# A change to a kernel

A Trainium2 kernel in raw Bass. Each change is traced through the code before it is run; then its result is given, and at the end why.

## The inputs

From the reference program:

~~~python
kernel_name = 'mk_gps_d1_gnn_r8_6d84d8'
~~~

The reference program's inputs, by name, type and shape:

~~~text
x: float32 [6250, 256]
src: int32 [200000]
dst: int32 [200000]
L0_gnn_W: float32 [256, 256]
L0_gnn_att_src: float32 [8, 32]
L0_gnn_att_dst: float32 [8, 32]
L0_gnn_bias: float32 [256]
L0_gnn_gamma: float32 [256]
L0_gnn_beta: float32 [256]
L0_mix_t: float32 [4]
L0_mix_w_qkv: float32 [256, 384]
L0_mix_mem_kv: float32 [2, 4, 32, 4]
L0_mix_w_out: float32 [128, 256]
L0_mix_b_out: float32 [256]
L0_mix_g_out: float32 [256]
L0_mix_g_pre: float32 [256]
L0_ffn_Wr: float32 [256, 8]
L0_ffn_br: float32 [8]
L0_ffn_W1: float32 [8, 256, 512]
L0_ffn_b1: float32 [8, 512]
L0_ffn_W2: float32 [8, 512, 256]
L0_ffn_b2: float32 [8, 256]
L0_ffn_gamma: float32 [256]
L0_ffn_beta: float32 [256]
~~~

## The kernel

This version passes the check below. Parts that the changes do not touch are left out, as marked.

~~~python
from contextlib import ExitStack
import concourse.bass as bass
from concourse import mybir
ALU = mybir.AluOpType
ACT = mybir.ActivationFunctionType
F32 = mybir.dt.float32
BF16 = mybir.dt.bfloat16
F32R = mybir.dt.float32r
I32 = mybir.dt.int32
U32 = mybir.dt.uint32
X = mybir.AxisListType.X
DVE = mybir.EngineType.DVE
PE = mybir.EngineType.PE
ds = bass.ds
P = 128
N, D, E = 6250, 256, 200000
H, C = 8, 32
T = -(-N // P)
LAST = N - (T - 1) * P
SUP = 7
NS = T // SUP
ROW = H * C + H
# ... lines 23 to 26 left out
U = 4
QUADS = -(-PAIRS // (4 * U)) * U
PC = -(-(QUADS * 4 + 16) // P)
MH, MD = 4, 32
MHID = MH * MD
NMEM = 4
EX, F = 8, 512
FC = F // P
# ... lines 35 to 40 left out
def gps_layer(nc, x, src, dst, W, att_src, att_dst, gnn_bias, gnn_gamma, gnn_beta, w_qkv, mem_kv, w_out, b_out,
# ... lines 42 to 47 left out
    with top:
        top.enter_context(nc.allow_non_contiguous_dma(reason="a few hundred single words, once"))
        sb, _ = alloc(top)
        bank = [top.enter_context(nc.psum_tensor(f"bank{i}", [P, 512], F32)) for i in range(8)]
        acc = sb("acc", [P, T, ROW])
        ident = sb("ident", [P, P])
        stats = sb("stats", [P, T, 2])
        y_sum = sb("y_sum", [P, 2])
        router = sb("router", [P, 3, EX])
        with ExitStack() as attention:
# ... lines 58 to 61 left out
            ones = sa("ones", [P, P])
# ... lines 63 to 65 left out
            qkv = sa("qkv", [P, T, 3 * MHID + 1])
            with ExitStack() as projection:
# ... lines 68 to 71 left out
                mv = sp("mv", [P, 2, SUP, 2])
# ... lines 73 to 80 left out
def pair_tables(nc, dst, src, edges_dram, pair_dram, ident, iota_row, ones, ones_bf, src_idx, dst_loc, pair_tile,
# ... lines 82 to 84 left out
    with ExitStack() as ctx:
        def sb(name, shape, dt=F32):
            return ctx.enter_context(nc.sbuf_tensor("pt_" + name, shape, dt))
        def sem(name):
            return ctx.enter_context(nc.semaphore(name))
# ... lines 90 to 102 left out
        shift = sb("shift", [P, T])
# ... lines 104 to 109 left out
        tile_i = sb("tile_i", [P, PC], I32)
        tile_node = sb("tile_node", [P, PC])
        row_f = sb("row_f", [P, PC])
        row_i = sb("row_i", [P, PC], I32)
        group = sb("group", [P, PC, 2 * GE], I32)
        whole, taken, buffers = flat(acc[:]), 0, []
        for n, width in ((PC, 2 * GE), (2, QKV0 + 3 * MHID), (2, D), (4, D)):
            buffers.append(whole[:, taken:taken + n * width].rearrange("p (n w) -> p n w", n=n))
            taken += n * width
        group_f, w, att, att_w = buffers
        gp = sb("gp", [P, 2])
        bn = sb("bn", [P, SUP, 6])
        s_w, s_x = sem("s_w"), sem("s_x")
        s_iota, s_pad, s_edges, s_first = sem("s_iota"), sem("s_pad"), sem("s_edges"), sem("s_first")
        s_below, s_counts, s_row, s_group, s_table = (sem("s_below"), sem("s_counts"), sem("s_row"), sem("s_group"),
                                                      sem("s_table"))
        s_pt, s_gf, s_tr, s_idx, s_chain = sem("s_pt"), sem("s_gf"), sem("s_tr"), sem("s_idx"), sem("s_chain")
        block = ctx.enter_context(nc.Block())
        COPIES = 8
        @block.sync
        def _(sp):
            sp.dma_start(edges_dram[0:full, 0:GE], src[0:full * GE].rearrange("(r w) -> r w", w=GE)).then_inc(s_edges, 16)
            sp.dma_start(edges_dram[0:full, GE:2 * GE], dst[0:full * GE].rearrange("(r w) -> r w", w=GE)).then_inc(s_edges, 16)
            sp.dma_start(edges_dram[full:full + 1, 0:rest], src[full * GE:E].rearrange("(r w) -> r w", r=1)).then_inc(s_edges, 16)
            sp.dma_start(edges_dram[full:full + 1, GE:GE + rest], dst[full * GE:E].rearrange("(r w) -> r w", r=1)).then_inc(s_edges, 16)
# ... lines 135 to 139 left out
            sp.wait_ge(s_table, 1)
# ... lines 141 to 146 left out
        def _(act):
            act.wait_ge(s_pad, 3)
            for half, (offset, groups) in enumerate(((0, GR), (GE - 1, full))):
# ... lines 150 to 154 left out
                if offset:
                    tail_ap = dst[whole * P * GE:(whole * P + tail) * GE].rearrange("(p w) -> p w", w=GE)[:, offset:offset + 1]
                    act.dma_start(first_i[0:tail, half * PC + whole:half * PC + whole + 1], tail_ap).then_inc(s_first, 16)
                else:
                    tail_ap = dst[whole * P * GE:(whole * P + tail - 1) * GE].rearrange("(p w) -> p w", w=GE)[:, 0:1]
                    act.dma_start(first_i[0:tail - 1, whole:whole + 1], tail_ap).then_inc(s_first, 16)
                    act.dma_start(first_i[tail - 1:tail, whole:whole + 1],
                                  dst[full * GE:full * GE + 1].rearrange("(p w) -> p w", w=1)).then_inc(s_first, 16)
# ... lines 163 to 171 left out
            for c in range(PC):
# ... lines 173 to 175 left out
                nc.scalar.activation(dst_loc[:, c * P:(c + 1) * P], t[:, GE:2 * GE], ACT.Copy, scale=-1.0
                                     ).then_inc(s_idx, 1)
        @block.gpsimd
        def _(pool):
            nc.gpsimd.iota(iota_i[:], pattern=[[1, P]], base=0, channel_multiplier=0)
            nc.gpsimd.iota(part_i[:], pattern=[[0, 1]], base=0, channel_multiplier=1)
            nc.gpsimd.iota(start_i[:], pattern=[[P, T + 1]], base=0, channel_multiplier=0)
            nc.gpsimd.iota(pair_i[:], pattern=[[P, PC]], base=0, channel_multiplier=1).then_inc(s_iota, 1)
            pool.wait_ge(s_row, 1)
            pool.wait_ge(s_edges, 16 * COPIES)
            for c in range(PC):
                nc.gpsimd.indirect_dma_start(out=group[:, c, :], out_offset=None, in_=edges_dram,
                                             in_offset=bass.IndirectOffsetOnAxis(ap=row_i[:, c:c + 1], axis=0)
                                             ).then_inc(s_group, 16)
            pool.wait_ge(s_group, 16 * PC)
        @block.vector
        def _(dve):
            links = [0]
            def link(ins):
                links[0] += 1
                ins.then_inc(s_chain, 1)
                dve.wait_ge(s_chain, links[0])
# ... lines 198 to 200 left out
            nc.vector.memset(ones[:], 1.0)
# ... lines 202 to 212 left out
            nc.vector.tensor_tensor(below[:], first_f[:].unsqueeze(2).to_broadcast([P, 2 * PC, T + 1]),
                                    start_f[:].unsqueeze(1).to_broadcast([P, 2 * PC, T + 1]), ALU.is_lt
                                    ).then_inc(s_below, 1)
            dve.wait_ge(s_counts, 1)
# ... lines 217 to 228 left out
            nc.vector.tensor_copy(tile_i[:], tile_f[:]).then_inc(s_table, 1)
# ... lines 230 to 237 left out
            nc.vector.tensor_copy(row_i[:], row_f[:]).then_inc(s_row, 1)
# ... lines 239 to 243 left out
            for k in range(2):
                for a in range(2):
                    nc.vector.tensor_reduce(w[:, k, D + a * H:D + (a + 1) * H],
                                            att_w[:, 2 * k + a, :].rearrange("p (h c) -> p h c", c=C), X, ALU.add)
            for k in range(2):
                done = nc.vector.tensor_scalar(w[:, k, QKV0:], w[:, k, QKV0:], gp[:, k:k + 1], None, ALU.mult)
            link(done)
            link(nc.vector.tensor_copy(w_part[:, 0, :, :], w[:]))
            nc.vector.tensor_tensor(w_part[:, 1, :, :], w[:], w_part[:, 0, :, :].bitcast(F32), ALU.subtract)
            dve.wait_ge(s_x, 16 * 3)
            for g in range(SUP):
                done = nc.vector.bn_stats(bn[:, g, :], xin[:, 0, g, :])
            link(done)
            for g in range(SUP):
                done = nc.vector.bn_aggr(mv[:, 0, g, :], bn[:, g, :])
            dve.wait_ge(s_group, 16 * PC)
            for c in range(PC):
                nc.vector.tensor_copy(group_f[:, c, 0:GE], group[:, c, 0:GE])
                nc.vector.tensor_scalar(group_f[:, c, GE:], group[:, c, GE:], tile_node[:, c:c + 1], None,
                                        ALU.subtract).then_inc(s_gf, 1)
        @block.tensor
        def _(pe):
            pe.wait_ge(s_below, 1)
            for half in range(2):
                for c in range(PC):
                    last = nc.tensor.matmul(bank[0][:, half * (T + 1):(half + 1) * (T + 1)], ones_bf[:],
                                            below[:, half * PC + c, :], start=(c == 0), stop=(c == PC - 1))
            last.then_inc(s_counts, 1)
            for c in range(PC):
                pe.wait_ge(s_gf, c + 1)
                if c >= 4:
                    pe.wait_ge(s_idx, c - 3)
# ... lines 276 to 279 left out
def project(nc, x, w_part, beta, xin, mv, xl_dram, base_dram, acc, node_logit, qkv, ident, bank):
    with ExitStack() as ctx:
        def sb(name, shape, dt=F32):
            return ctx.enter_context(nc.sbuf_tensor("pj_" + name, shape, dt))
        def sem(name):
            return ctx.enter_context(nc.semaphore(name))
# ... lines 286 to 291 left out
        s_var, s_dev, s_squared, s_sum = (sem("pj_" + n) for n in ("var", "dev", "squared", "sum"))
        s_low, s_chain, s_xn, s_sq, s_rn, s_tp, s_xt, s_mm, s_xl, s_base, s_xls, s_fence = (
            sem(n) for n in ("s_low", "s_chain", "s_xn", "s_sq", "s_rn", "s_tp", "s_xt", "s_mm", "s_xl",
                             "s_base", "s_xls", "s_fence"))
        s_x = [sem("s_x_even"), sem("s_x_odd")]
        s_stored = [sem("s_stored_even"), sem("s_stored_odd")]
        block = ctx.enter_context(nc.Block())
        HIGH, LOW = 0, 1
# ... lines 300 to 322 left out
        def _(sp):
            for b in range(2):
                sp.sem_inc(s_stored[b], 16)
                sp.sem_inc(s_x[b], 16)
# ... lines 327 to 372 left out
            def link(ins, s=None):
                links[0] += 1
                ins.then_inc(s_chain, 1)
                dve.wait_ge(s_chain, links[0] if s is None else s * LINKS + (A0 + links[0]))
# ... lines 377 to 504 left out
def edge_phase(nc, mem_kv, w_out, b_out, g_out, xl_dram, base_dram, acc, node_logit, qkv, src_idx, dst_loc,
               pair_tile, ident, iota_row, ones, bank):
    with ExitStack() as ctx:
        def sb(name, shape, dt=F32):
            return ctx.enter_context(nc.sbuf_tensor("ed_" + name, shape, dt))
        def sem(name):
            return ctx.enter_context(nc.semaphore("e_" + name))
# ... lines 512 to 515 left out
        idx = sb("idx", [P, U * 4], I32)
        logit = sb("logit", [P, 2, 4, H])
        s_rows = [sem(f"rows{u}") for u in range(U)]
        (s_idx, s_hot, s_tr, s_hotT, s_node, s_logit, s_exp, s_scaled, s_sum, s_added, s_chain, s_fence) = (
            sem(n) for n in ("idx", "hot", "tr", "hotT", "node", "logit", "exp", "scaled", "sum", "added", "chain",
                             "fence"))
        s_apart = sem("apart")
# ... lines 523 to 525 left out
        s_lmax, s_ltp, s_lcol, s_lbc, s_bound, s_self, s_self_w = (
            sem(n) for n in ("lmax", "ltp", "lcol", "lbc", "bound", "self", "self_w"))
# ... lines 528 to 534 left out
        top_keys = sb("top_keys", [P, 4, MHID])
# ... lines 536 to 544 left out
        rden = sb("rden", [P, 1])
# ... lines 546 to 551 left out
        (s_in, s_kmax, s_ktp, s_kcol, s_kneg, s_kbc, s_kready, s_meme, s_memt, s_mem, s_side) = (
            sem(n) for n in ("in", "kmax", "ktp", "kcol", "kneg", "kbc", "kready", "meme", "memt", "mem", "side"))
        (s_kd, s_ke, s_kfree, s_ctx, s_qd, s_qe, s_qchain, s_qs, s_ctxn, s_ctxt, s_ctxT, s_mw, s_wd) = (
            sem(n) for n in ("kd", "ke", "kfree", "ctx", "qd", "qe", "qchain", "qs", "ctxn", "ctxt", "ctxT", "mw",
                             "wd"))
        (s_mq, s_mt, s_mqT, s_mo, s_mread, s_msq, s_rm, s_radd) = (
            sem(n) for n in ("mq", "mt", "mqT", "mo", "mread", "msq", "rm", "radd"))
        s_base = sem("base")
        keys = qkv[:, :, MHID:2 * MHID]
        TURNS = QUADS // U
        LINKS = 3
        TWOS = T // 2
        segments, at = [], 0
        for kind, turns in (("self loops", 1), ("last self loops", 1), ("key parts", 1), ("key maximum", 1), ("keys", NS - 1), ("last keys", 1), ("queries", NS), ("context", 1),
                            ("mix", TWOS), ("last mix", 1), ("norms", 1), ("rest", TWOS), ("last rest", 1)):
            segments.append((kind, at, turns))
            at += turns
        segments.append(("", at, TURNS - 1 - at))
        block = ctx.enter_context(nc.Block())
        def run(eng, turn):
            for kind, first, turns in segments:
                if turns == 1:
                    turn(first, kind, 0)
                else:
                    with eng.Fori(first, first + turns) as i:
# ... lines 577 to 584 left out
        def _(sp):
# ... lines 586 to 589 left out
            sp.sem_inc(s_radd, 1)
# ... lines 591 to 595 left out
            sp.dma_start(base[0:LAST, 0, :], base_dram[(T - 1) * P:N, :]).then_inc(s_base, 16)
        @block.gpsimd
        def _(pool):
# ... lines 599 to 604 left out
            pool.wait_ge(s_idx, U)
            for u in range(U):
                gather(u)
            with pool.Fori(0, TURNS - 1) as i:
                for u in range(U):
                    q = i * U + u
                    pool.wait_ge(s_sum, q * 4 + 4)
                    pool.wait_ge(s_idx, q + (U + 1))
                    pool.sem_inc(s_fence, 1)
                    gather(u)
        @block.scalar
        def _(act):
            def side(kind, j, u):
                if kind == "key maximum" and u == 2:
                    act.wait_ge(s_kneg, 1)
                    nc.scalar.activation(mem_e[:], mem[:, 0, :], ACT.Exp, bias=kcol[:, 2:3]).then_inc(s_meme, 1)
                elif kind in ("keys", "last keys") and u == 1:
                    j = j if kind == "keys" else NS - 1
                    act.wait_ge(s_kd, j + 1)
                    act.wait_ge(s_kfree, j + 1)
                    nc.scalar.activation(key_exp[:], keys[:, ds(j * SUP, SUP), :], ACT.Exp).then_inc(s_ke, 1)
                elif kind == "queries" and u == 1:
                    act.wait_ge(s_qd, j + 1)
                    q = qkv[:, ds(j * SUP, SUP), 0:MHID]
                    nc.scalar.activation(q, q, ACT.Exp).then_inc(s_qe, 1)
                elif kind in ("mix", "last mix"):
                    j, n = (j, 2) if kind == "mix" else (TWOS, 1)
                    if u == 0:
                        nc.scalar.copy(q_two[:, 0:n, :], qkv[:, ds(j * 2, n), 0:MHID]).then_inc(s_mq, 1)
                    elif u == 1:
                        act.wait_ge(s_mt, j + 1)
                        nc.scalar.copy(qT[:, 0:n * P], bank[6][:, 0:n * P]).then_inc(s_mqT, 1)
                    elif u == 3:
# ... lines 638 to 647 left out
            def copy_indices(q, u):
                nc.scalar.copy(idx[:, 4 * u:4 * u + 4],
                               src_idx[:, ds(q * 4, 4)]).then_inc(s_idx, 1)
            def copy_hotT(q, u):
                act.wait_ge(s_tr, q + 1)
                nc.scalar.copy(hotT[:, u, :], bank[2 + u % 2][:]).then_inc(s_hotT, 1)
# ... lines 654 to 657 left out
            def one_hots(q, u):
                if not (isinstance(q, int) and q == 0):
                    act.wait_ge(s_hot, q)
                for k in range(4):
                    done = nc.scalar.activation(apart[:, k, :], iota_row[:], ACT.Square,
                                                bias=dst_loc[:, ds(q * 4 + k, 1)])
                done.then_inc(s_apart, 1)
                act.wait_ge(s_apart, q + 1)
                nc.scalar.activation(hot[:, u, :, :], apart[:], ACT.Relu, bias=1.0, scale=-1.0).then_inc(s_hot, 1)
            act.sem_inc(s_mread, 1)
# ... lines 668 to 673 left out
            nc.scalar.activation(acc[:, :, D:ROW], self_z[:], ACT.Exp).then_inc(s_self_w, 1)
# ... lines 675 to 693 left out
        def _(dve):
# ... lines 695 to 697 left out
            def link(ins, i):
                links[0] += 1
                ins.then_inc(s_chain, 1)
                return i * (LINKS * U) + (LINKS + links[0])
            def then(ins):
                side_links[0] += 1
                ins.then_inc(s_side, 1)
                dve.wait_ge(s_side, side_links[0])
            SELF = [0, 4 * U, 6 * U, 8 * U, 10 * U, T]
            QUARTER = (T - 1) // 4
            def scale_self(n):
                part = acc[:, SELF[n]:SELF[n + 1], :]
                f = part[:, :, 0:D].rearrange("p t (h c) -> p t h c", c=C)
                then(V.tensor_tensor(f, f, part[:, :, D:ROW].unsqueeze(3).to_broadcast(
                    [P, SELF[n + 1] - SELF[n], H, C]), ALU.mult))
            def side(kind, j, u):
                if kind in ("self loops", "last self loops"):
                    if u % 2 == 0:
                        scale_self(1 + u // 2 + (2 if kind == "last self loops" else 0))
                elif kind == "key parts":
                    part = keys[:, u * QUARTER:(u + 1) * QUARTER, :]
                    then(V.tensor_reduce(top_keys[:, u, :], part.rearrange("p t d -> p d t"), X, ALU.max))
                elif kind == "key maximum":
                    if u == 0:
                        then(V.tensor_reduce(top_key[:], top_keys[:].rearrange("p t d -> p d t"), X, ALU.max))
                        V.tensor_tensor(top_key[0:LAST, :], top_key[0:LAST, :], keys[0:LAST, T - 1, :], ALU.max
                                        ).then_inc(s_kmax, 1)
                    elif u == 1:
                        dve.wait_ge(s_ktp, 1)
                        V.tensor_reduce(kcol[:, 0:1], bank[6][:, 0:P], X, ALU.max)
                        dve.wait_ge(s_in, 64)
                        then(V.tensor_reduce(kcol[:, 1:2], mem[:, 0, :], X, ALU.max))
                        V.tensor_tensor(kcol[:, 1:2], kcol[:, 0:1], kcol[:, 1:2], ALU.max).then_inc(s_kcol, 1)
                        dve.wait_ge(s_kcol, 1)
                        V.tensor_scalar(kcol[:, 2:3], kcol[:, 1:2], -1.0, None, ALU.mult).then_inc(s_kneg, 1)
                    elif u == 2:
                        dve.wait_ge(s_kbc, 1)
                        V.tensor_copy(key_max[:], bank[7][:, 0:P]).then_inc(s_kready, 1)
                    else:
                        dve.wait_ge(s_memt, 1)
                        V.tensor_copy(mem_k[:], bank[6][0:NMEM, 0:P])
                        V.tensor_copy(mem_v[:, 0:MHID], bank[6][0:NMEM, P:2 * P]).then_inc(s_mem, 1)
                elif kind in ("keys", "last keys") and u == 0:
                    k = keys[:, ds((j if kind == "keys" else NS - 1) * SUP, SUP), :]
                    dve.wait_ge(s_kready, 1)
                    V.tensor_tensor(k, k, key_max[:].unsqueeze(1).to_broadcast([P, SUP, MHID]), ALU.subtract
                                    ).then_inc(s_kd, 1)
                elif kind == "queries":
                    q = qkv[:, ds(j * SUP, SUP), 0:MHID].rearrange("p t (h d) -> p t h d", d=MD)
                    wide = [P, SUP, MH, MD]
                    if u == 0:
                        V.tensor_reduce(qmax[:], q, X, ALU.max).then_inc(s_qchain, 1)
                        dve.wait_ge(s_qchain, j * 3 + 1)
                        V.tensor_tensor(q, q, qmax[:].unsqueeze(3).to_broadcast(wide), ALU.subtract
                                        ).then_inc(s_qd, 1)
                    elif u == 2:
                        dve.wait_ge(s_qe, j + 1)
                        dve.wait_ge(s_qs, j + 1)
                        dve.sem_inc(s_fence, 1)
                        V.tensor_reduce(qsum[:], q, X, ALU.add).then_inc(s_qchain, 1)
                        dve.wait_ge(s_qchain, j * 3 + 2)
                        V.reciprocal(qsum[:], qsum[:]).then_inc(s_qchain, 1)
                    elif u == 3:
                        dve.wait_ge(s_qchain, j * 3 + 3)
                        V.tensor_tensor(q, q, qsum[:].unsqueeze(3).to_broadcast(wide), ALU.mult).then_inc(s_qs, 1)
                elif kind == "context":
                    if u == 0:
                        dve.wait_ge(s_ctx, 1)
                        then(V.reciprocal(rden[:], bank[6][:, MHID:MHID + 1]))
                        then(V.tensor_scalar(ctx_n[:], bank[6][:, 0:MHID], rden[:, 0:1], float(MD) ** -0.5, ALU.mult,
                                             ALU.mult))
# ... lines 769 to 772 left out
                    elif u == 1:
# ... lines 774 to 783 left out
                elif kind in ("rest", "last rest"):
# ... lines 785 to 791 left out
                    elif u == 2:
# ... lines 793 to 795 left out
                        V.tensor_tensor(rest, rest, base[:, 0:n, :], ALU.add).then_inc(s_radd, 1)
            def edge_logits(i, turn, q, u, between):
# ... lines 798 to 803 left out
                dve.wait_ge(s_chain, at)
                at = link(V.scalar_tensor_tensor(out=z, in0=z, scalar=SLOPE, in1=z, op0=ALU.mult, op1=ALU.max), i)
                between(1)
                dve.wait_ge(s_chain, at)
                at = link(V.tensor_tensor(z, z, own[:, :, H:], ALU.subtract), i)
                between(2)
                dve.wait_ge(s_chain, at)
                V.tensor_scalar(z, z, 0.0, None, ALU.min).then_inc(s_logit, 1)
            def scale(q, u, a):
                r = rows[:, 4 * u + 2 * a:4 * u + 2 * a + 2, :]
                f = r[:, :, 0:D].rearrange("p k (h c) -> p k h c", c=C)
                V.tensor_tensor(f, f, r[:, :, D:ROW].unsqueeze(3).to_broadcast([P, 2, H, C]), ALU.mult
                                ).then_inc(s_scaled, 1)
            def add(q, m, tile):
# ... lines 818 to 820 left out
                V.tensor_tensor(into, into, bank[m % 2][:, 0:ROW], ALU.add).then_inc(s_added, 1)
# ... lines 822 to 829 left out
            V.tensor_reduce(top_col[0:H, :], bank[6][0:H, 0:P], X, ALU.max).then_inc(s_lcol, 1)
            dve.wait_ge(s_lbc, 1)
            then(V.tensor_tensor(bound, own_logit, bank[6][:, 0:H].unsqueeze(1).to_broadcast([P, T, H]), ALU.add))
            then(V.scalar_tensor_tensor(out=bound, in0=bound, scalar=SLOPE, in1=bound, op0=ALU.mult, op1=ALU.max))
            dve.sem_inc(s_bound, 1)
            then(V.tensor_tensor(self_z[:], self_z[:], bound, ALU.subtract))
            V.tensor_scalar(self_z[:], self_z[:], 0.0, None, ALU.min).then_inc(s_self, 1)
            V.memset(ctx_b[:], 0.0)
            then(V.memset(mem_v[:, MHID:], 1.0))
            dve.sem_inc(s_qs, 1)
            dve.sem_inc(s_added, 2)
            dve.wait_ge(s_self_w, 1)
            scale_self(0)
            links[0] = -LINKS
            edge_logits(0, 0, 0, 0, lambda n: None)
            def turn(i, kind, j, last=False):
                links[0] = 0
                begin = kind == "self loops"
                for u in range(U):
                    q = i * U + u
                    end = last and u == U - 1
                    if u % 2 == 0:
                        first = begin and u == 0
                        tiles = tiles_of(DVE, 0 if first else i * (4 * U) + (4 * u - 2))
# ... lines 854 to 874 left out
                if last:
                    tiles = tiles_of(DVE, (QUADS - 1) * 4)
# ... lines 877 to 880 left out
        def _(pe):
            def side(kind, j, u):
                if kind == "key maximum":
# ... lines 884 to 894 left out
                    else:
                        pe.wait_ge(s_mem, 1)
                        nc.tensor.matmul(bank[6][:, 0:MHID + 1], mem_k[:], mem_v[:], start=True, stop=False)
                        pe.sem_inc(s_kfree, 1)
                elif kind in ("keys", "last keys") and u == 2:
                    end = kind == "last keys"
# ... lines 901 to 907 left out
                    done.then_inc(s_ctx if end else s_kfree, 1)
# ... lines 909 to 944 left out
            def sums(q, u, m):
                pe.wait_ge(s_scaled, q * 2 + (m // 2 + 1))
# ... lines 947 to 961 left out
            def turn(i, kind, j, last=False):
                for u in range(U):
                    q = i * U + u
                    if u % 2 == 0 and not (last and u > 1):
                        tiles = tiles_of(PE, i * (4 * U) + (4 * u + 8))
# ... lines 967 to 976 left out
def combine(nc, Wr, br, gnn_bias, gnn_gamma, acc, stats, y_sum, router, qkv, ident, ones, bank):
    with ExitStack() as ctx:
        def sb(name, shape, dt=F32):
            return ctx.enter_context(nc.sbuf_tensor("cb_" + name, shape, dt))
        def sem(name):
# ... lines 982 to 997 stand in the diff
        turns = [(s, n) for t in range(NS + 1) for s, n in ((t, 0), (t - 1, 1)) if 0 <= s < NS]
        place = {turn: n + 1 for n, turn in enumerate(turns)}
        @block.sync
        def _(sp):
            for n, v in enumerate((gnn_bias, gnn_gamma)):
                sp.dma_start(gain[:, n, :], v.partition_broadcast(P)).then_inc(s_par, 16)
            sp.dma_start(router[:, 0:2, :], Wr.rearrange("(k p) e -> p k e", p=P)).then_inc(s_router, 16)
            sp.dma_start(router[:, 2, :], br.partition_broadcast(P)).then_inc(s_router, 16)
            sp.wait_ge(s_router, 32)
        @block.vector
        def _(dve):
            V = nc.vector
            links = [0]
            def link(ins):
                links[0] += 1
                ins.then_inc(s_chain, 1)
                dve.wait_ge(s_chain, links[0])
            def divide(s):
                z = acc[:, tiles(s), 0:D].rearrange("p t (h c) -> p t h c", c=C)
                V.tensor_tensor(z, z, rden[:, tiles(s), :].unsqueeze(3).to_broadcast([P, SUP, H, C]), ALU.mult
                                ).then_inc(s_den, 1)
            def variance(s, n):
# ... lines 1020 to 1026 left out
                var = mv[:, tiles(s), n, 1]
                V.tensor_scalar(var, var, LN_EPS, None, ALU.add).then_inc(s_var, 1)
            def scale_shift(s, n):
                m, r = mv[:, tiles(s), n, 0], mv[:, tiles(s), n, 1]
                dve.wait_ge(s_dev, place[s, n])
                link(V.reciprocal(r, r))
                if n == 1:
                    V.tensor_copy(stats[:, tiles(s), :], mv[:, tiles(s), 1, :])
# ... lines 1035 to 1042 stand in the diff
                if s < NS:
                    dve.wait_ge(s_biased, s + 1)
                    variance(s, 0)
                    if s + 2 < NS:
                        divide(s + 2)
                    scale_shift(s, 0)
                if s >= 1:
                    dve.wait_ge(s_z, s)
                    variance(s - 1, 1)
                    scale_shift(s - 1, 1)
                if s < NS:
# ... lines 1054 to 1061 stand in the diff
            def bias(s):
                pool.wait_ge(s_den, s + 1)
                nc.gpsimd.tensor_tensor(mixed[:, s % 2, :, :], acc[:, tiles(s), 0:D],
# ... lines 1065 to 1071 stand in the diff
                if s + 2 < NS:
                    pool.wait_ge(s_z, s + 1)
                    bias(s + 2)
        @block.scalar
        def _(act):
            for s, n in turns:
                var = mv[:, tiles(s), n, 1]
# ... lines 1079 to 1106 stand in the diff
            return ctx.enter_context(nc.sbuf_tensor("ex_" + name, shape, dt))
        def sem(name):
            return ctx.enter_context(nc.semaphore("f_" + name))
        HIGH, LOW = 0, 1
        PARTS = ((LOW, HIGH), (HIGH, LOW), (HIGH, HIGH))
# ... lines 1112 to 1116 left out
        which = sb("which", [P, 2])
# ... lines 1118 to 1121 left out
        w1 = sb("w1", [P, 2, 2, 2, F], F32R)
# ... lines 1123 to 1128 left out
        hidden = sb("hidden", [P, 4, 4 * P])
        hT = sb("hT", [P, 2, 2 * FC, SUP * P], F32R)
        bn = sb("bn", [P, SUP, 6])
        mv = sb("mv", [P, SUP, 2])
        res = sb("res", [P, 2, SUP, D])
# ... lines 1134 to 1142 stand in the diff
        block = ctx.enter_context(nc.Block())
        last = (NS - 1) // 2
        UNITS = 4 * FC
        def supers(eng, body):
            with eng.Fori(0, last) as i:
                for b in range(2):
                    body(i, b, P)
            body(last, 0, LAST)
# ... lines 1151 to 1153 left out
        def _(sp):
            sp.dma_start(gain[:, 0, :], ffn_gamma.partition_broadcast(P)).then_inc(s_par, 16)
            sp.dma_start(gain[:, 1, :], ffn_beta.partition_broadcast(P)).then_inc(s_par, 16)
            for b in range(2):
                sp.sem_inc(s_stored[b], 16)
# ... lines 1159 to 1173 left out
        def _(pool):
            nc.gpsimd.iota(off_i[:], pattern=[[P, FC]], base=0, channel_multiplier=1).then_inc(s_off, 1)
            pool.wait_ge(s_idx, 1)
# ... lines 1177 to 1194 left out
            pool.wait_ge(s_par, 32)
            pool.wait_ge(s_b2, 1)
            def body(i, b, rows):
                s = i * 2 + b
                x2 = acc[:, ds(s * SUP, SUP), 0:D]
                pool.wait_ge(s_y, s + 1)
                pool.sem_inc(s_fence, 1)
                nc.gpsimd.tensor_tensor(x2, x2, gain[:, 1:2, :].to_broadcast([P, SUP, D]), ALU.add).then_inc(s_xb, 1)
                pool.wait_ge(s_tp, s * 4 + 4)
                pool.sem_inc(s_fence, 1)
                nc.gpsimd.tensor_tensor(y[:, b, :, :], y[:, b, :, :], b2r[:].to_broadcast([P, SUP, D]),
                                        ALU.add).then_inc(s_yb, 1)
            supers(pool, body)
        @block.vector
        def _(dve):
            links = [0]
            def link(ins):
                links[0] += 1
                ins.then_inc(s_chain, 1)
                dve.wait_ge(s_chain, links[0])
            V = nc.vector
            dve.wait_ge(s_off, 1)
            link(V.tensor_copy(off_f[:], off_i[:]))
            dve.wait_ge(s_lg, 1)
            link(V.tensor_tensor(a[:, 0, :], bank[0][:, 0:EX], router[:, 2, :], ALU.add))
            def softmax(src, dst, n):
                link(V.tensor_reduce(top8[:, 0:1], src, X, ALU.max))
                V.tensor_scalar(dst, src, top8[:, 0:1], None, ALU.subtract).then_inc(s_e, 1)
                dve.wait_ge(s_ee, n)
# ... lines 1224 to 1235 left out
            V.tensor_tensor(a[:, 7, 0:1], top8[:, 1:2], top8[:, 0:1], ALU.subtract).then_inc(s_e, 1)
# ... lines 1237 to 1244 left out
            V.tensor_copy(idx_i[:], idx_f[:]).then_inc(s_idx, 1)
            def norm(i, b):
# ... lines 1247 to 1251 left out
                done.then_inc(s_y, 1)
            def yT_lows(i, b, pieces):
                s = i * 2 + b
                for k, half in pieces:
                    lo, hi = halves[half]
                    dve.wait_ge(s_yT, s * 4 + (2 * k + half + 1))
                    V.tensor_tensor(yT[:, b, LOW, k, lo * P:hi * P], bank[half][:, 0:(hi - lo) * P],
                                    yT[:, b, HIGH, k, lo * P:hi * P].bitcast(F32), ALU.subtract).then_inc(s_yT_low, 1)
            norm(0, 0)
            dve.wait_ge(s_ee, 3)
            link(V.tensor_scalar(a[:, 7, 1:2], a[:, 7, 0:1], 1.0, None, ALU.add))
# ... lines 1263 to 1272 stand in the diff
                    done = V.tensor_scalar(b2_in[:, e, :], b2_in[:, e, :], a[:, 7, 2 + e:3 + e], None, ALU.mult)
                link(done)
                V.tensor_tensor(b2r[:, 0, :], b2_in[:, 0, :], b2_in[:, 1, :], ALU.add).then_inc(s_b2, 1)
            def mixture_w2():
                dve.wait_ge(s_w2_in, 16 * 2 * FC)
                for e in range(2):
                    done = V.tensor_scalar(w2_in[:, e, :, :], w2_in[:, e, :, :], a[:, 7, 2 + e:3 + e], None, ALU.mult)
                link(done)
                link(V.tensor_copy(w2[:, HIGH, :, :, :], w2_in))
                done = V.tensor_tensor(w2[:, LOW, :, :, :], w2_in, w2[:, HIGH, :, :, :].bitcast(F32), ALU.subtract)
                link(done)
                dve.sem_inc(s_w2, 1)
# ... lines 1285 to 1291 left out
            def tail_statistics(i, b, tail_link):
                dve.sem_inc(s_fence, 1)
# ... lines 1294 to 1296 left out
                V.tensor_scalar(mv[:, :, 1], mv[:, :, 1], LN_EPS, None, ALU.add).then_inc(s_var, 1)
            def tail_center(i, b, tail_link):
                dve.wait_ge(s_dev, i * 2 + b + 1)
# ... lines 1300 to 1304 left out
            def tail_add(i, b, tail_link):
                s = i * 2 + b
                dve.wait_ge(s_xb, s + 1)
                dve.sem_inc(s_fence, 1)
# ... lines 1309 to 1313 left out
                dve.sem_inc(s_res, 1)
            def body(i, b, rows, before):
# ... lines 1316 to 1318 left out
                for n in range(UNITS):
                    ef, half = n // 2, n % 2
                    lo, hi = halves[half]
                    dve.wait_ge(s_act, s * UNITS + (4 + n + 1))
                    V.tensor_tensor(hT[:, LOW, ef, lo * P:hi * P], hidden[:, n % 4, 0:(hi - lo) * P],
                                    hT[:, HIGH, ef, lo * P:hi * P].bitcast(F32), ALU.subtract).then_inc(s_low, 1)
# ... lines 1325 to 1363 left out
        def _(act):
            for n, row in enumerate((1, 6)):
                act.wait_ge(s_e, n + 1)
                nc.scalar.activation(a[:, row, :], a[:, row, :], ACT.Exp).then_inc(s_ee, 1)
            act.wait_ge(s_e, 3)
            nc.scalar.activation(a[:, 7, 0:1], a[:, 7, 0:1], ACT.Exp).then_inc(s_ee, 1)
            def copy_yT(i, b, pieces):
                s = i * 2 + b
                for k, half in pieces:
                    lo, hi = halves[half]
# ... lines 1374 to 1379 stand in the diff
                for n in range(UNITS):
                    ef, half = n // 2, n % 2
                    lo, hi = halves[half]
                    unit, bias = bank[2 + n % 4][:, 0:(hi - lo) * P], b1c[:, ef // FC, ef % FC:ef % FC + 1]
                    act.wait_ge(s_h, s * UNITS + (n + 1))
                    if n < 4 and before is None:
                        pass
                    else:
                        act.wait_ge(s_low, s * UNITS + (n - 3))
                    nc.scalar.activation(hidden[:, n % 4, 0:(hi - lo) * P], unit, ACT.Gelu, bias=bias)
                    nc.scalar.activation(hT[:, HIGH, ef, lo * P:hi * P], unit, ACT.Gelu, bias=bias).then_inc(s_act, 1)
                    if n == 3 and before is not None:
                        deviations(*before)
                    if n == EARLY and rows == P:
# ... lines 1394 to 1396 left out
            def deviations(i, b):
                act.wait_ge(s_var, i * 2 + b + 1)
                nc.scalar.activation(mv[:, :, 1], mv[:, :, 1], ACT.Sqrt).then_inc(s_dev, 1)
# ... lines 1400 to 1407 left out
        def _(pe):
# ... lines 1409 to 1411 left out
            done.then_inc(s_lg, 1)
            pe.sem_inc(s_act, 4)
            pe.sem_inc(s_read, 2)
            pe.sem_inc(s_yT_low, 2)
            def transposes(i, b, pieces):
                s = i * 2 + b
                pe.wait_ge(s_y, s + 1)
# ... lines 1419 to 1426 left out
            pe.wait_ge(s_w1, 1)
            def body(i, b, rows):
                s = i * 2 + b
                pe.wait_ge(s_yT_low, s * 4 + 6)
# ... lines 1431 to 1436 stand in the diff
                            done = nc.tensor.matmul(bank[2 + n % 4][:, 0:(hi - lo) * P],
                                                    w1[:, wp, ef // FC, k, (ef % FC) * P:(ef % FC + 1) * P],
                                                    yT[:, b, yp, k, lo * P:hi * P], start=(k == 0 and m == 0),
                                                    stop=(k == 1 and m == 2))
# ... lines 1441 to 1445 left out
                pe.wait_ge(s_w2, 1)
                for g in range(SUP):
                    pe.wait_ge(s_low, s * UNITS + (UNITS - 1 if g < halves[0][1] else UNITS))
# ... lines 1449 to 1479 left out
~~~

## The check

Each version is built for the chip and then run in the instruction-level simulator with its race detector on. The run must end, and the outputs must be finite and agree with the reference within bounds. A version can fail by a data race, a semaphore race, a deadlock, NaN or inf, wrong values, a read of memory that it has not written, or a refusal by the build. The simulator fills memory that was never written with NaN and refuses most reads of bytes that still belong to an earlier tile.

## Change 1, to the kernel above

~~~diff
--- before.py
+++ after.py
@@ -982,16 +982,15 @@
             return ctx.enter_context(nc.semaphore("m_" + name))
         gain = sb("gain", [P, 2, D])
         zero2 = sb("zero2", [P, 2])
+        shift_sum = sb("shift_sum", [P, 1])
         mixed = sb("mixed", [P, 2, SUP, D])
-        y = sb("y", [P, 1, SUP, D])
         rden = sb("rden", [P, T, H])
         bn = sb("bn", [P, 2, SUP, 6])
         mv = sb("mv", [P, T, 2, 2])
         shift = sb("shift", [P, T, 2])
-        (s_par, s_chain, s_zero, s_den, s_biased, s_var, s_dev, s_shift, s_normed, s_scaled, s_z, s_y, s_ysum,
-         s_router) = (
+        (s_par, s_chain, s_zero, s_den, s_biased, s_var, s_dev, s_shift, s_normed, s_scaled, s_z, s_ysum, s_router) = (
             sem(n) for n in ("par", "chain", "zero", "den", "biased", "var", "dev", "shift", "normed", "scaled", "z",
-                             "y", "ysum", "router"))
+                             "ysum", "router"))
         block = ctx.enter_context(nc.Block())
         def tiles(s):
             return slice(s * SUP, (s + 1) * SUP)
@@ -1035,8 +1034,9 @@
                 V.scalar_tensor_tensor(out=shift[:, tiles(s), n], in0=m, scalar=-1.0, in1=r, op0=ALU.mult,
                                        op1=ALU.mult).then_inc(s_shift, 1)
             V.memset(zero2[:], 0.0).then_inc(s_zero, 1)
-            link(V.reciprocal(rden[:], acc[:, :, D:ROW]))
+            link(V.reciprocal(rden[:, tiles(0), :], acc[:, tiles(0), D:ROW]))
             divide(0)
+            link(V.reciprocal(rden[:, SUP:, :], acc[:, SUP:, D:ROW]))
             divide(1)
             dve.wait_ge(s_par, 32)
             for s in range(NS + 1):
@@ -1054,8 +1054,14 @@
                     dve.wait_ge(s_normed, s + 1)
                     V.tensor_tensor(mixed[:, s % 2, :, :], mixed[:, s % 2, :, :],
                                     gain[:, 1:2, :].to_broadcast([P, SUP, D]), ALU.mult).then_inc(s_scaled, 1)
-            dve.wait_ge(s_ysum, NS)
-            V.tensor_scalar(y_sum[:, 0:2], bank[2][:, 0:2], 1.0 / N, None, ALU.mult).then_inc(s_zero, 1)
+                if s == NS - 1:
+                    dve.wait_ge(s_scaled, NS)
+                    V.tensor_tensor(acc[:, tiles(s), 0:D], mixed[:, s % 2, :, :], qkv[:, tiles(s), MHID:3 * MHID],
+                                    ALU.add).then_inc(s_z, 1)
+            dve.wait_ge(s_ysum, 1)
+            link(V.tensor_reduce(shift_sum[:], bank[3][:, 0:T], X, ALU.add))
+            V.tensor_scalar(y_sum[:, 0:2], bank[2][:, 0:2], shift_sum[:, 0:1], 1.0 / N, ALU.add, ALU.mult
+                            ).then_inc(s_zero, 1)
         @block.gpsimd
         def _(pool):
             pool.wait_ge(s_par, 32)
@@ -1065,7 +1071,7 @@
                                         gain[:, 0:1, :].to_broadcast([P, SUP, D]), ALU.add).then_inc(s_biased, 1)
             bias(0)
             bias(1)
-            for s in range(NS):
+            for s in range(NS - 1):
                 pool.wait_ge(s_scaled, s + 1)
                 nc.gpsimd.tensor_tensor(acc[:, tiles(s), 0:D], mixed[:, s % 2, :, :],
                                         qkv[:, tiles(s), MHID:3 * MHID], ALU.add).then_inc(s_z, 1)
@@ -1079,28 +1085,27 @@
                 act.wait_ge(s_var, place[s, n])
                 nc.scalar.activation(var, var, ACT.Sqrt).then_inc(s_dev, 1)
                 act.wait_ge(s_shift, place[s, n])
-                if n == 1 and s >= 1:
-                    act.wait_ge(s_ysum, s)
-                for g in range(SUP):
-                    t = s * SUP + g
-                    src = mixed[:, s % 2, g, :] if n == 0 else acc[:, t, 0:D]
-                    dst = mixed[:, s % 2, g, :] if n == 0 else y[:, 0, g, :]
-                    done = nc.scalar.activation(dst, src, ACT.Identity, bias=shift[:, t, n:n + 1],
-                                                scale=mv[:, t, n, 1:2])
-                done.then_inc(s_y if n else s_normed, 1)
+                if n == 0:
+                    for g in range(SUP):
+                        t = s * SUP + g
+                        done = nc.scalar.activation(mixed[:, s % 2, g, :], mixed[:, s % 2, g, :], ACT.Identity,
+                                                    bias=shift[:, t, 0:1], scale=mv[:, t, 0, 1:2])
+                    done.then_inc(s_normed, 1)
         @block.tensor
         def _(pe):
             pe.wait_ge(s_zero, 1)
             nc.tensor.matmul(bank[2][:, 0:2], ident[:], zero2[:], start=True, stop=False)
             for s in range(NS):
-                pe.wait_ge(s_y, s + 1)
+                pe.wait_ge(s_shift, place[s, 1])
                 for g in range(SUP):
-                    end = s == NS - 1 and g == SUP - 1
-                    r = LAST if end else P
+                    t = s * SUP + g
+                    r = LAST if t == T - 1 else P
                     for k in range(2):
-                        t = nc.tensor.matmul(bank[2][:, k:k + 1], y[0:r, 0, g, k * P:(k + 1) * P], ones[0:r, 0:1],
-                                             start=False, stop=end and k == 1)
-                t.then_inc(s_ysum, 1)
+                        nc.tensor.matmul(bank[2][:, k:k + 1], acc[0:r, t, k * P:(k + 1) * P], mv[0:r, t, 1, 1:2],
+                                         start=False, stop=t == T - 1 and k == 1)
+            nc.tensor.matmul(bank[3][:, 0:T - 1], ones[:], shift[:, 0:T - 1, 1], start=True, stop=True)
+            nc.tensor.matmul(bank[3][:, T - 1:T], ones[0:LAST, :], shift[0:LAST, T - 1, 1:2], start=True, stop=True
+                             ).then_inc(s_ysum, 1)
 def experts(nc, W1, b1, W2, b2, ffn_gamma, ffn_beta, acc, stats, y_sum, router, ident, bank, out):
     with ExitStack() as ctx:
         def sb(name, shape, dt=F32):
@@ -1134,9 +1139,9 @@
         w1_in = flat(hidden[:]).rearrange("p (e k f) -> p e k f", e=2, k=2)
         w2_in = res[:].rearrange("p b g d -> p (b g) d")[:, 0:2 * FC, :].rearrange("p (e f) d -> p e f d", e=2)
         b2_in = res[:].rearrange("p b g d -> p (b g) d")[:, 2 * FC:2 * FC + 2, :]
-        (s_par, s_chain, s_fence, s_lg, s_e, s_ee, s_idx, s_off, s_w1_in, s_w1, s_b1, s_b2_in, s_b2, s_w2_in, s_w2,
+        (s_par, s_chain, s_fence, s_lg, s_e, s_ee, s_idx, s_off, s_w1_in, s_w1_high, s_w1, s_b1, s_b2_in, s_b2, s_w2_in, s_w2,
          s_y, s_tp, s_yT, s_yT_low, s_h, s_act, s_low, s_o, s_read, s_yb, s_xb, s_res, s_var, s_dev, s_tail) = (
-            sem(n) for n in ("par", "chain", "fence", "lg", "e", "ee", "idx", "off", "w1_in", "w1", "b1", "b2_in",
+            sem(n) for n in ("par", "chain", "fence", "lg", "e", "ee", "idx", "off", "w1_in", "w1_high", "w1", "b1", "b2_in",
                              "b2", "w2_in", "w2", "y", "tp", "yT", "yT_low", "h", "act", "low", "o", "read", "yb",
                              "xb", "res", "var", "dev", "tail"))
         s_stored = [sem("stored_even"), sem("stored_odd")]
@@ -1263,10 +1268,10 @@
             link(V.reciprocal(a[:, 7, 2:3], a[:, 7, 1:2]))
             link(V.tensor_tensor(a[:, 7, 3:4], a[:, 7, 0:1], a[:, 7, 2:3], ALU.mult))
             yT_lows(0, 0, ((0, 0), (0, 1), (1, 0), (1, 1)))
-            dve.wait_ge(s_w1_in, 16 * 4)
-            link(V.tensor_copy(w1[:, HIGH, :, :, :], w1_in))
-            V.tensor_tensor(w1[:, LOW, :, :, :], w1_in, w1[:, HIGH, :, :, :].bitcast(F32), ALU.subtract
-                            ).then_inc(s_w1, 1)
+            for e in range(2):
+                dve.wait_ge(s_w1_high, e + 1)
+                V.tensor_tensor(w1[:, LOW, e, :, :], w1_in[:, e, :, :], w1[:, HIGH, e, :, :].bitcast(F32),
+                                ALU.subtract).then_inc(s_w1, 1)
             def mixture_b2():
                 dve.wait_ge(s_b2_in, 16 * 2)
                 for e in range(2):
@@ -1374,6 +1379,9 @@
                     act.wait_ge(s_tp, s * 4 + (2 * k + half + 1))
                     nc.scalar.copy(yT[:, b, HIGH, k, lo * P:hi * P], bank[half][:, 0:(hi - lo) * P]).then_inc(s_yT, 1)
             copy_yT(0, 0, ((0, 0), (0, 1), (1, 0), (1, 1)))
+            act.wait_ge(s_w1_in, 16 * 4)
+            for e in range(2):
+                nc.scalar.copy(w1[:, HIGH, e, :, :], w1_in[:, e, :, :]).then_inc(s_w1_high, 1)
             act.wait_ge(s_b1, 16 * 2 * FC)
             def body(i, b, rows, before):
                 s = i * 2 + b
@@ -1431,6 +1439,8 @@
                 for n in range(UNITS):
                     ef, half = n // 2, n % 2
                     lo, hi = halves[half]
+                    if n == UNITS // 2:
+                        pe.wait_ge(s_w1, 2)
                     pe.wait_ge(s_act, s * UNITS + (n + 1))
                     for k in range(2):
                         for m, (wp, yp) in enumerate(PARTS):
~~~

### Trace

1. The hunks in order.
 - Combine, allocation: `y` and `s_y` go, `shift_sum` [P,1] arrives.
 - `rden`'s reciprocal is split into tiles(0) and the rest.
 - The final add for s = NS-1 moves from gpsimd to vector and increments `s_z`. `y_sum` is now formed from bank[2] and a reduce of bank[3].
 - The gpsimd loop shrinks to `range(NS - 1)`.
 - Scalar no longer writes `y` for n = 1.
 - Tensor reads `acc` and `mv` directly and adds two matmuls into bank[3]; `s_ysum` goes up once.
 - Experts: `s_w1_high` is new. Scalar writes w1 HIGH per expert, vector writes w1 LOW per expert with two `s_w1` increments, and tensor waits for `s_w1` 2 at n == UNITS // 2.

2. Constants: T = ceil(6250/128) = 49, LAST = 6250 - 48*128 = 106, NS = 7, FC = 512/128 = 4, UNITS = 16. Space shrinks by `y` (7*256*4 = 7168 bytes per partition) and grows by a single [P,1] tile, so no sum is needed.

3. Reciprocal split: does `divide(1)` read `rden` before it is written? The first `link` waits for tiles(0), `divide(0)` uses only those, and the second `link` covers `SUP:` before `divide(1)`. `link` counts both on `s_chain`. Closed.

4. `s_z` now has two incrementers. Can an increment from vector satisfy a wait meant for gpsimd's? Gpsimd gives 1..6 for s = 0..5. Vector at s = 6 runs `dve.wait_ge(s_z, s)`, that is 6, before its own add, so its increment is always the seventh. Gpsimd's waits are `s_z` >= s+1 for s+2 < 7, at most 5. At s = 7 vector waits for 7. Every wait has one meaning.

5. The moved add reads `mixed[:, 0]`, which vector has just multiplied; `dve.wait_ge(s_scaled, NS)` needs 7 and the multiply of s = 6 gives the seventh, so the same-engine read after write is guarded. It writes acc tiles(6). Gpsimd's bias(6) read of those tiles finished before `s_biased` 7, which vector waited for at the top of s = 6. The `if` stands beside `if s < NS:` in the loop and follows it at s = 6. No gap here.

6. Removing scalar's n = 1 pass: the waits on `s_y` and on `s_ysum` per s both disappear with their increments. Scalar still takes `s_var` and `s_shift` in `turns` order: (0,0), (1,0), (0,1), (2,0), ..., (6,1). Vector emits the same order, (s,0) then (s-1,1), so `place[6,1]` = 14 is reached by 14 increments. No wait is left without a supplier.

7. Tensor at super s waits for `s_shift` >= place[s,1]. That increment is on the `shift` write, after `link(V.reciprocal(r, r))` and after variance(s,1), which waited for `s_z` s+1. So acc tiles(s) is final and `mv[..., 1, 1]` holds the reciprocal deviation. For s = 0 the value is 3, for s = 3 it is place[3,1] = 9, and for s = 6 it is 14. Later `divide` calls write other tiles. Does anything overwrite the `mv` slice later? Printed writes go to other supers. Closed.

8. Arithmetic: a normalised value is x*r + shift. The bank[2] columns sum x*r over nodes for each channel; bank[3] column t sums shift over tile t's nodes, equal on every partition through `ones`. `shift_sum` adds 49 columns. (bank[2] + shift_sum)/N is the mean. The last tile is cut to 106 rows in both places. The formula agrees.

9. PSUM: the second bank[3] matmul has start=True in the same bank as the first. Does that destroy columns 0:48? The Trainium skill's PSUM page says `first_mm` clears written bits, not data, and nothing accumulates into those columns afterwards. Bank[2] is a separate bank, with start only on the zero matmul, so its accumulation is unaffected. Vector reads both banks after `s_ysum` 1 on the last matmul; matmuls complete in program order by the TensorE page. `shift_sum` is linked before use as a pointer scalar, paired with an fp32 immediate. Closed.

10. Experts, w1 HIGH on scalar: `act.wait_ge(s_w1_in, 16 * 4)` precedes both copies, and vector waits for `s_w1_high` e+1 before reading HIGH of expert e. Vector reads `w1_in` too; its data has landed because scalar waited for all 64. Fine as a data path.

11. Tensor: units n = 0..7 have ef = n // 2 = 0..3, so `ef // FC` = 0; n = 8 has ef = 4, expert 1. `pe.wait_ge(s_w1, 1)` covers expert 0 LOW and `s_w1` 2 at n = 8 covers expert 1. The weights themselves are guarded.

12. `w1_in` is a view: `flat(hidden[:]).rearrange("p (e k f) -> p e k f", e=2, k=2)`. Hidden is [P, 4, 512], 2048 words. Expert 0 takes words 0..1023, hidden slots 0 and 1. Expert 1 takes words 1024..2047, slots 2 and 3. Scalar overwrites the slots in its body: `nc.scalar.activation(hidden[:, n % 4, ...], unit, ACT.Gelu, bias=bias)`. Is vector's expert-1 LOW subtraction finished before the write at n = 2?

13. Scalar's order at the first body: HIGH copies, `s_b1`, then n = 0, 1, 2. At n = 2 it waits for `s_h` 3, and the `s_low` wait is skipped because `n < 4 and before is None` holds for a first body with no predecessor. So only `s_h` can supply an order.

14. Tensor's unit 2 needs `s_w1` 1, `s_yT_low` 6 (2 seeded plus four pieces, which vector does before w1 LOW) and `s_act` 3 (4 seeded). None implies the second `s_w1` increment. Therefore scalar's write of hidden slot 2, and slot 3 at n = 3, has no happens-before relation with vector's read `w1_in[:, 1, :, :]` of the same bytes. Slots 0 and 1 are ordered by `s_w1` 1, since tensor waits for it.

15. Could another printed wait close it? Before the change the sole `s_w1` increment came after the whole LOW subtraction, so tensor's wait for 1 also protected all four slots. The new wait for 2 comes at n = 8, after slots 2 and 3 were already released for overwriting. Scalar's `s_w1_high` increments say nothing of vector's reads. The first unit on which scalar needs `s_low` is n = 4, too late. The left-out tail of the tensor unit loop is unseen; an equivalent wait there for n < 8 would make the added one at n = 8 pointless.

16. Weighing: combine's changes trace clean. The expert change leaves a write-after-read on hidden slots 2 and 3, scalar Gelu against vector subtraction, unordered whatever the schedule. In time the subtraction may usually finish first, since three units of matmuls intervene, so the values could come out right; a detector that follows semaphore order should still report it. The forecast is a data race.

Verdict before the run: it fails with a data race (chance of passing: 10 in 100).

### Result

The version failed with a data race.

~~~text
RaceCondition: Single-core race (core 0)
WRITE(ex_hidden) without proper synchronization with prior op READ(ex_hidden) which is DVE instruction #4821, but this WRITE is only synchronized with DVE instructions through #4820.
Prior Instruction I-12824 : DVE TensorTensor wait:S[f_w1_high]>=2 out=[dt.float32r@ex_w1_set+3072:[[4096, 128], [1, 1024]]] in=[dt.float32@ex_hidden_set+1024:[[2048, 128], [1, 1024]], dt.float32@ex_w1_set+1024:[[4096, 128], [1, 1024]]] op=AluOpType.subtract  update:S[f_w1]++1
Current Instruction I-13946 : ACT Activation wait:S[f_h]>=3 out=[dt.float32@ex_hidden_set+1024:[[2048, 128], [1, 512]]] in=[dt.float32@bank4_set:[[512, 128], [1, 512]], dt.float32@ex_b1c_set+1:[[8, 128], [1, 1]], 1, 0] func=ActivationFunctionType.Gelu 
~~~

## Trying a fix

Steps 12 to 15 found this fault. WRITE(ex_hidden) is I-13946, Gelu at n = 2 after f_h >= 3; the READ is DVE #4821, I-12824, expert 1's subtraction, whose f_w1 increment scalar never awaits. Scalar needs `s_w1` 2 there; tensor may still start expert 0's units after 1.

~~~diff
--- before.py
+++ after.py
@@ -1392,5 +1392,6 @@
                     act.wait_ge(s_h, s * UNITS + (n + 1))
                     if n < 4 and before is None:
-                        pass
+                        if n == 2:
+                            act.wait_ge(s_w1, 2)
                     else:
                         act.wait_ge(s_low, s * UNITS + (n - 3))
~~~

The second `s_w1` increment sits on the racing subtraction, so scalar's writes of slots 2 and 3 now follow it; slots 0 and 1 keep their order through `s_w1` 1 and `s_h`. Vector needs only `s_w1_high` 2 for it, which scalar gives before the body, so no cycle arises. No count or space changes. What remains is a second fault in left-out lines or in the values, which the stop may have hidden; passing is likely. Chance of passing: 90 in 100.

The patched version passed the check.

The run confirms that `act.wait_ge(s_w1, 2)` closes the race; the patched version was not run on a chip. The patch cures the fault, and the split copies and per-expert counts stay. It gives up the overlap of scalar's Gelus at n = 2 and 3 with expert 1's subtraction in the first body; their writes to `hidden` were the unsafe part, and from n = 4 on the `s_low` wait already held scalar behind that subtraction. The combine hunks passed with the rest, and no run tested them alone.

## Why change 1 failed

The Trainium skill's architecture page gives the deciding rule: engines meet only through semaphores, and unsynced access to the same memory is a real hazard. Before the change, the sole `s_w1` increment followed the whole subtraction, so tensor's wait for 1 protected all four slots through `s_h`. A chip is exposed, since scalar could overwrite words that vector has yet to read; wrong values there were not run.

The trace in hindsight. The forecast of a data race was right, and steps 12 to 14 decided it. Step 13 takes from a left-out call that the first body has `before` as None, and step 15 leaves the unseen tail of the tensor loop open. The failing run bears out both, since the detector found no order for the write beyond the first `s_w1` increment. Step 16's guess that the values may come out right was not tested on the unpatched version. The combine changes have no report against them in either run, and the patched version keeps them and passes.

To carry over. When one completion count is split into parts, check every engine that relied on the old count, whether it reads the results or overwrites the source buffer, including through an aliased view, and find which of the new counts its waits imply for the part it touches.
